# A change to a kernel

A Trainium2 kernel in raw Bass. Each change is traced through the code before it is run; then its result is given, and at the end why.

## The inputs

The reference program's inputs, by name, type and shape:

~~~text
x: float32 [4, 1024, 256]
ctx_1024: float32 [4, 77, 256]
L0_xattn_Wq: float32 [256, 1024]
L0_xattn_bq: float32 [1024]
L0_xattn_Wk: float32 [256, 1024]
L0_xattn_bk: float32 [1024]
L0_xattn_Wv: float32 [256, 1024]
L0_xattn_bv: float32 [1024]
L0_xattn_Wo: float32 [1024, 256]
L0_xattn_bo: float32 [256]
L0_xattn_gamma: float32 [256]
L0_xattn_beta: float32 [256]
L0_ffn_Wg: float32 [256, 32]
L0_ffn_W1: float32 [32, 256, 128]
L0_ffn_W2: float32 [32, 128, 256]
L0_ffn_W3: float32 [32, 256, 128]
L0_ffn_Ws1: float32 [256, 256]
L0_ffn_Ws2: float32 [256, 256]
L0_ffn_Ws3: float32 [256, 256]
~~~

## The kernel

This version passes the check below. Parts that the changes do not touch are left out, as marked.

~~~python
from contextlib import ExitStack
import concourse.bass as bass
from concourse import mybir
F32 = mybir.dt.float32
BF16 = mybir.dt.bfloat16
U8 = mybir.dt.uint8
I32 = mybir.dt.int32
U32 = mybir.dt.uint32
ALU = mybir.AluOpType
ACT = mybir.ActivationFunctionType
AX = mybir.AxisListType.X
P = 128
BANK = 512
# ... lines 14 to 16 left out
def attention_moe_kernel(nc, x, ctx, Wq, bq, Wk, bk, Wv, bv, Wo, bo, gamma, beta,
                         Wg, W1, W2, W3, Ws1, Ws2, Ws3, out):
    B, S, D = x.shape
    SK = ctx.shape[1]
    HD = Wq.shape[1]
    DH = 64
    NH = HD // DH
    E, _, H = W1.shape
    HS = Ws1.shape[1]
    TOPK = 4
    EPS_LN, EPS_ATT = 1e-5, 1e-3
    T = B * S
    KC = D // P
    HP = HD // P
    HK = NH * SK
    CK = (HK + P - 1) // P
    HKP = CK * P
    BK = B * SK
    HB = BANK // SK
    SB = -(-NH // HB)
    TG = 4
    GT = TG * P
    NT = T // P
    NG = NT // TG
    CAP = 4 * T * TOPK // E
# ... lines 42 to 44 left out
    ROW = D + 2 * E
    Y_AT, W_AT = D, D + E
# ... lines 47 to 57 left out
    MID = NG // 2
# ... lines 59 to 64 left out
    xn2T_d = nc.dram_tensor("xn2T_d", [NG, P, KC * GT], F32, kind="Internal").ap()
    x2_d = nc.dram_tensor("x2_d", [T, D], F32, kind="Internal").ap()
    y_d = nc.dram_tensor("y_d", [YROWS, D], F32, kind="Internal").ap()
    with ExitStack() as stack:
        def sb(name, shape, dt=F32, scope=stack):
            return scope.enter_context(nc.sbuf_tensor(name, shape, dt))
# ... lines 71 to 77 left out
        A = avo[:, :, 0:KC * HK].rearrange("p b (k n) -> p k b n", k=KC)
        VO = avo[:, :, KC * HK:AVO].rearrange("p b (c n) -> p b c n", c=CK)
# ... lines 80 to 84 left out
        before = sb("before", [P, P], BF16)
        onesb = sb("onesb", [P, P], BF16)
        iota_e = sb("iota_e", [P, E])
        region = sb("region", [P, E])
        region0 = sb("region0", [P, E])
# ... lines 90 to 93 left out
        ln1 = sb("ln1", [P, NT, 2])
        ln1g = sb("ln1g", [P, 2, TG, 2])
        wg = sb("wg", [P, KC, E])
        ws13 = sb("ws13", [P, KC, 2 * HS])
        ws2 = sb("ws2", [P, KC, D])
        gamma_b = sb("gamma_b", [P, D])
        beta_b = sb("beta_b", [P, D])
        zero = sb("zero", [P, D])
        filler = sb("filler", [P, ROW])
# ... lines 103 to 108 stand in the diff
        wk_sb = sb("wk_sb", [P, KC, HD], scope=p0)
        wv_sb = sb("wv_sb", [P, KC, HD], scope=p0)
        wo_sb = sb("wo_sb", [P, HP, D], scope=p0)
        NB = 3 * HP + KC
        bias_rows = sb("bias_rows", [NB, P], scope=p0)
        biasT = sb("biasT", [P, NB], scope=p0)
# ... lines 115 to 121 left out
        voT = sb("voT", [P, B, HKP], scope=p0)
        st1 = sb("st1", [P, NT, 6], scope=p0)
        mv1 = sb("mv1", [P, NT, 2], scope=p0)
        nw1 = sb("nw1", [P, 4, NT], scope=p0)
        p0.close()
        xin = sb("xin", [P, TG, D])
# ... lines 128 to 134 stand in the diff
        count = sb("count", [P, E])
        fill_at = sb("fill_at", [P, E], I32)
        nblk_i = sb("nblk_i", [P, 2, E], I32)
        nblk = sb("nblk", [P, E])
        upto = sb("upto", [P, E, E])
        blocks_upto = sb("blocks_upto", [P, E])
# ... lines 141 to 148 left out
        nmax = sb("nmax", [P, 2, NH], scope=p1)
        ssum = sb("ssum", [P, 2, NH], scope=p1)
# ... lines 151 to 154 left out
        x2 = sb("x2", [P, 2, TG, D], scope=p1)
        rows = sb("rows", [P, 2, TG, ROW], scope=p1)
# ... lines 157 to 162 left out
        nw3 = sb("nw3", [P, 4, TG], scope=p1)
        nmr3 = sb("nmr3", [P, TG], scope=p1)
        logits = sb("logits", [P, TG, E], scope=p1)
# ... lines 166 to 168 left out
        lexp = sb("lexp", [P, TG, E], scope=p1)
# ... lines 170 to 176 left out
        pos = sb("pos", [P, TG, E], scope=p1)
# ... lines 178 to 183 left out
        slot = sb("slot", [P, 2, TG, TOPK], U32, scope=p1)
# ... lines 185 to 191 left out
        eo = sm[:, :, :].rearrange("p i n -> p (i n)")[:, 0:NX * D].rearrange("p (q d) -> p q d", q=NX)
        yrow = sb("yrow", [P, NX], U32)
        base = sb("base", [P, NT, D])
        final_at = RING * TOPK * TG * D
        gate_at = final_at + RING * TG * D
        assert gate_at + 2 * KC * GT <= E * EW
        ysum = big[:, 0:final_at].rearrange("p (i k t d) -> p i k t d", i=RING, k=TOPK, t=TG)
# ... lines 199 to 204 stand in the diff
        def bank(i, n=1):
            return psum[:, i * BANK:(i + n) * BANK]
        scores_ps, pt_ps, o_ps, m_ps = bank(0, 3), bank(3, 3), bank(6), bank(7)
        def head_scores(h0, h1):
            at = h0 // HB * BANK + h0 % HB * SK
            return scores_ps[:, at:at + (h1 - h0) * SK]
        s = {n: sem(n) for n in """consts_raw consts upto_raw upto_ready
# ... lines 212 to 214 left out
            xn_ready xt_psum xnT_sbuf scores_psum nmax_ready exped inverted probs_ready
            pt_psum pT_sbuf out_psum res_ready res_stats mv2_ready scaled_ready ln2_step xb_ready x2_ready
            x2_stats mv3_ready ln3_step nmr3_ready rows_ready xn2T_psum xn2T_sbuf xn2T_stored
            logits_psum logits_sbuf lmax_ready lshifted lexped lsum_ready linv_ready prob_ready top_ready topi_ready
            topf_ready onehot_ready mask_ready gsum_ready earlier_ready prefix_psum pos_sbuf valid_ready base_ready
# ... lines 220 to 226 left out
        lists_ready = [sem(f"lists_ready{p}") for p in range(2)]
        x2_stored = [sem(f"x2_stored{p}") for p in range(2)]
        ld_xg = [sem(f"ld_xg{p}") for p in range(2)]
        ld_x = [sem(f"ld_xblk{i}") for i in range(NX)]
        scattered = [sem(f"scattered{i}") for i in range(NX)]
        ld_x2g = [sem(f"ld_x2g{p}") for p in range(2)]
        base_stored = [sem(f"base_stored{p}") for p in range(2)]
# ... lines 234 to 236 left out
        def wait(eng, name, n):
            if not isinstance(n, int) or n > 0:
                eng.wait_ge(s[name] if isinstance(name, str) else name, n)
# ... lines 240 to 249 left out
        def ago(j, p, d):
            return j + (p - d) // 2, (p - d) % 2
        def live(j, p):
            return not isinstance(j, int) or 0 <= 2 * j + p < NG
        def tile_ago(j, p, t, d):
            return (*ago(j, p, -((t - d) // TG)), (t - d) % TG)
        def num(j, p, t=None):
            return j * 2 + p if t is None else j * (2 * TG) + (p * TG + t)
        def wrap(n, size):
            return n % size
        def phase1(eng, step, first=1):
# ... lines 261 to 266 stand in the diff
                        step(j, p, t)
        def drain(step, first, last):
            for n in range(first, last + 1):
                step(NG // 2 + n // (2 * TG), n // TG % 2, n % TG)
        def turns(eng, stages, order, n, load_turn=None):
# ... lines 272 to 311 left out
        def p0_moved(eng, *qs):
            for e in ("act", "dve"):
                last = max((moved_by[e].index(q) for q in qs if mover[q] == e), default=None)
                if last is not None:
                    eng.wait_ge(s["p0_" + e], last + 1)
# ... lines 317 to 322 left out
        def phase1_over(eng):
            for p in range(2):
                eng.wait_ge(lists_ready[p], 16 * TG * TOPK * NG // 2)
                eng.wait_ge(x2_stored[p], 16 * NG // 2)
            eng.wait_ge(s["xn2T_stored"], 16 * NG)
            eng.wait_ge(s["weights_ready"], NG)
# ... lines 329 to 331 left out
        def _(sp):
# ... lines 333 to 352 left out
            def load_x(j, p, t):
                sp.dma_start(xin[:, t, :], xt[bass.ds(wrap(num(j, p, t), NT) * P, P), :]).then_inc(ld_xin[t], 16)
# ... lines 355 to 369 left out
            def step(j, p, t):
                jn, pn = ago(j, p, -1)
# ... lines 372 to 377 left out
                if t == 2 and live(j, p):
                    wait(sp, "x2_ready", num(*ago(j, p, 1)) * TG)
                    sp.dma_start(xres[:, p, :, :], xt[bass.ds(num(j, p) * GT, GT), :]
                                 .rearrange("(t p) d -> p t d", p=P)).then_inc(ld_xres[p], 16)
                if t == 3 and live(*ago(j, p, 1)):
                    jh, ph = ago(j, p, 1)
                    wait(sp, "x2_ready", (num(jh, ph) + 1) * TG)
                    sp.dma_start(x2_d[bass.ds(num(jh, ph) * GT, GT), :].rearrange("(t p) d -> p t d", p=P),
                                 x2[:, ph, :, :]).then_inc(x2_stored[ph], 16)
                if t == 1 and live(*ago(j, p, 2)):
                    jh, ph = ago(j, p, 2)
                    wait(sp, "xn2T_sbuf", (num(jh, ph) + 1) * 2)
                    sp.dma_start(xn2T_d[bass.ds(num(jh, ph), 1), :, :].rearrange("o p n -> (o p) n"),
                                 xn2T[:, :, :].rearrange("p k n -> p (k n)")).then_inc(s["xn2T_stored"], 16)
            for p in range(2):
                for t in range(TG):
                    step(0, p, t)
            with sp.Fori(1, NG // 2 - 1) as j:
                for p in range(2):
                    for t in range(TG):
# ... lines 398 to 419 stand in the diff
            for t in range(TG):
                sp.wait_ge(ld_xin[t], 16 * (NG + 1))
# ... lines 422 to 438 stand in the diff
                sp.reg_load(fill_from, fill_at[0:1, e:e + E // 4])
# ... lines 440 to 448 stand in the diff
            first_row = [sp.alloc_register(f"first_row{q}") for q in range(NX)]
            def load_turn(i):
                sp.reg_load(first_row, tab[0:1, bass.ds(i * NX, NX)])
                for q in range(NX):
                    at = sp.snap(first_row[q], min_val=0, max_val=DUMMY)
                    wait(sp, "eo_ready", (i - 1) * NX + (q + 1))
# ... lines 455 to 461 stand in the diff
                sp.wait_ge(base_stored[p], 16 * MID // 2)
            for g in range(MID, NG):
                sp.dma_start(xg_end[g - MID], xn2T_d[g:g + 1, :, :].rearrange("o p (k n) -> (o p) k n", k=KC)
                             ).then_inc(ld_xg_end, 16)
            with sp.Fori(1, NG + 1) as i:
                load_turn(i)
                sp.dma_start(base[:, bass.ds((i - 1) * TG, TG), :], x2_d[bass.ds((i - 1) * GT, GT), :]
                             .rearrange("(t p) d -> p t d", p=P)).then_inc(s["ld_base"], 16)
            with sp.Fori(NG + 1, TURNS) as i:
# ... lines 471 to 474 left out
            def load_y(g):
                wait(sp, "ysum_step", (g - RING + 1) * TOPK)
# ... lines 477 to 479 left out
            def store_final(g):
                wait(sp, "ysum_step", (g + 1) * TOPK)
# ... lines 482 to 489 left out
            for p in range(RING):
                sp.wait_ge(stored[p], 16 * NG // RING)
        @block.gpsimd
        def _(pool):
# ... lines 494 to 510 left out
            for rows_sb, at in ((filler, YPAIRS), (dummy_rows, YPAIRS + E * P)):
                pool.iota(rows_sb[:, Y_AT:W_AT], [[P, E]], base=at, channel_multiplier=1, **kw).then_inc(s["consts_raw"], 1)
# ... lines 513 to 525 left out
            def step(j, p, t):
# ... lines 527 to 537 left out
                if t < 3 and live(*ago(j, p, 3)):
# ... lines 539 to 544 left out
                    for i in range(*((0, 4), (4, 10), (10, 16))[t]):
                        tt, k = i // TOPK, i % TOPK
# ... lines 547 to 564 left out
        def p0_copy(eng, dst, src, bias=None):
# ... lines 566 to 598 left out
        def _(act):
# ... lines 600 to 606 left out
            def norm_x(j, p, t):
                wait(act, "ln1g_ready", num(j, p) + 1)
                wait(act, "res_ready", num(j, p, t) + (1 - TG))
                wait(act, ld_xin[t], (num(j, p) + 1) * 16)
                nc.scalar.activation(xn[:, t, :], xin[:, t, :], ACT.Identity, scale=ln1g[:, p, t, 0:1],
                                     bias=ln1g[:, p, t, 1:2]).then_inc(s["xn_ready"], 1)
            def move_xnT(j, p, t):
                wait(act, "scores_psum", (num(j, p, t) - 1) * SB)
                wait(act, "xt_psum", num(j, p, t) + 1)
                nc.scalar.activation(xnT[:, t % 2, :, :].rearrange("p k n -> p (k n)"), pt_ps[:, HKP:HKP + D], ACT.Copy
                                     ).then_inc(s["xnT_sbuf"], 1)
            def move_xn2T(jh, ph, half):
                g = num(jh, ph)
                wait(act, "xn2T_stored", g * 16)
                wait(act, "xn2T_psum", g * 2 + (half + 1))
                nc.scalar.activation(xn2T[:, :, half * 2 * P:(half + 1) * 2 * P],
                                     m_ps.rearrange("p (k n) -> p k n", k=KC), ACT.Copy).then_inc(s["xn2T_sbuf"], 1)
            act.wait_ge(s["p0_psum"], number[("v", HP - 1)] + 1)
            norm_x(0, 0, 0)
# ... lines 626 to 696 stand in the diff
                    shared_silu(g, c)
            phase1_over(act)
            act.wait_ge(s["tab_ready"], 2)
            def silu(b, q, _):
                wait(act, "eh_ready", b - 1)
                wait(act, "eh_psum", b + 1)
                nc.scalar.activation(eg[:, q % 2, :], bank(2 + q % 2)[:, 0:H], ACT.Silu).then_inc(s["eg_ready"], 1)
            def move_eo(b, q, e):
                x = q % NX
                wait(act, scattered[x], (b - x) * (16 // NX))
                nc.scalar.activation(yrow[:, x:x + 1], xblk[:, x, bass.ds(e + Y_AT, 1)], ACT.Copy
                                     ).then_inc(s["yrow_ready"], 1)
                wait(act, "eo_psum", b + 1)
                nc.scalar.activation(eo[:, x, :], bank(6 + q % 2)[:, 0:D], ACT.Copy,
                                     scale=xblk[:, x, bass.ds(e + W_AT, 1)]).then_inc(s["eo_ready"], 1)
# ... lines 712 to 715 left out
        def rsqrt(dve, name, base, var, eps, w):
            def after(i):
                dve.wait_ge(s[name], base + i)
            nc.vector.tensor_scalar(w[:, 0, :], var, eps, None, ALU.add).then_inc(s[name], 1)
# ... lines 720 to 723 left out
            nc.vector.tensor_scalar(w[:, 2, :].bitcast(I32), w[:, 1, :].bitcast(I32), -1.0, float(RSQRT_SEED),
                                    ALU.mult, ALU.add).then_inc(s[name], 1)
# ... lines 726 to 735 left out
        def _(dve):
# ... lines 737 to 804 left out
            def second_scale(jh, ph):
                g = num(jh, ph)
                wait(dve, "mv2_ready", (g + 1) * TG)
                rsqrt(dve, "ln2_step", g * RSQRT_OPS, mv2[:, :, 1], EPS_ATT, nw2)
            def residual(jh, ph):
                g = num(jh, ph)
                wait(dve, "xb_ready", g + 1)
                wait(dve, "ln2_step", (g + 1) * RSQRT_OPS)
                for t in range(TG):
                    wait(dve, "scaled_ready", g * TG + (t + 1))
                    wait(dve, x2_stored[ph], jh * 16)
                    wait(dve, "rows_ready", (g - 1) * TG)
                    nc.vector.scalar_tensor_tensor(x2[:, ph, t, :], scaled[:, t, :], nw2[:, 2, t:t + 1],
                                                   xres[:, ph, t, :], ALU.mult, ALU.add).then_inc(s["x2_ready"], 1)
            def third_norm(jh, ph):
                g = num(jh, ph)
                for t in range(TG):
                    wait(dve, "x2_ready", g * TG + (t + 1))
                    nc.vector.bn_stats(st3[:, t, :], x2[:, ph, t, :]).then_inc(s["x2_stats"], 1)
                x2_stats_due((g + 1) * TG)
                for t in range(TG):
                    nc.vector.bn_aggr(mv3[:, t, :], st3[:, t, :]).then_inc(s["mv3_ready"], 1)
            def third_scale(jh, ph):
                g = num(jh, ph)
                wait(dve, "rows_ready", g * TG)
                wait(dve, "mv3_ready", (g + 1) * TG)
                rsqrt(dve, "ln3_step", g * RSQRT_OPS, mv3[:, :, 1], EPS_LN, nw3)
                wait(dve, "ln3_step", (g + 1) * RSQRT_OPS)
                nc.vector.scalar_tensor_tensor(nmr3[:, :], mv3[:, :, 0], -1.0, nw3[:, 2, :], ALU.mult, ALU.mult
                                               ).then_inc(s["nmr3_ready"], 1)
            def over_e(a):
                return a.unsqueeze(2).to_broadcast([P, TG, E])
            def shift_logits(jh, ph):
                g = num(jh, ph)
                wait(dve, "logits_sbuf", g + 1)
                nc.vector.tensor_reduce(lmax[:, :], logits[:, :, :], AX, ALU.max).then_inc(s["lmax_ready"], 1)
                wait(dve, "lmax_ready", g + 1)
                nc.vector.tensor_tensor(lexp[:, :, :], logits[:, :, :], over_e(lmax[:, :]), ALU.subtract
                                        ).then_inc(s["lshifted"], 1)
            def choose(jh, ph):
                g = num(jh, ph)
                wait(dve, "lexped", g + 1)
                nc.vector.tensor_reduce(lsum[:, :], lexp[:, :, :], AX, ALU.add).then_inc(s["lsum_ready"], 1)
                wait(dve, "lsum_ready", g + 1)
                nc.vector.reciprocal(linv[:, :], lsum[:, :]).then_inc(s["linv_ready"], 1)
                wait(dve, "linv_ready", g + 1)
                nc.vector.tensor_tensor(prob[:, :, :], lexp[:, :, :], over_e(linv[:, :]), ALU.mult
                                        ).then_inc(s["prob_ready"], 1)
                probs_due(g + 1)
                for t in range(TG):
                    nc.vector.max(top[:, t, :], prob[:, t, :]).then_inc(s["top_ready"], 1)
                tops_due((g + 1) * TG)
                for t in range(TG):
                    nc.vector.max_index(topi[:, t, :], top[:, t, :], prob[:, t, :]).then_inc(s["topi_ready"], 1)
            def mark(jh, ph):
                g = num(jh, ph)
                wait(dve, "topi_ready", (g + 1) * TG)
                nc.vector.tensor_copy(topf[:, :, :], topi[:, :, 0:TOPK]).then_inc(s["topf_ready"], 1)
                wait(dve, "topf_ready", g + 1)
                nc.vector.tensor_tensor(onehot[:, :, :, :].rearrange("p t k e -> p (t k) e"),
                                        iota_e[:, :].unsqueeze(1).to_broadcast([P, TG * TOPK, E]),
                                        topf[:, :, :].rearrange("p t k -> p (t k)").unsqueeze(2)
                                        .to_broadcast([P, TG * TOPK, E]), ALU.is_equal).then_inc(s["onehot_ready"], 1)
                wait(dve, "onehot_ready", g + 1)
                with nc.allow_low_precision(reason="sums of at most one 1"):
                    nc.vector.tensor_reduce(mask[:, :, :], onehot[:, :, :, :].rearrange("p t k e -> p t e k"), AX,
                                            ALU.add).then_inc(s["mask_ready"], 1)
                wait(dve, "mask_ready", g + 1)
                wait(dve, "prefix_psum", g)
                nc.vector.tensor_reduce(gsum[:, :], mask[:, :, :].rearrange("p t e -> p e t"), AX, ALU.add
                                        ).then_inc(s["gsum_ready"], 1)
                wait(dve, "gsum_ready", g + 1)
                nc.vector.tensor_tensor(before_sum[:, 1 - ph, :], before_sum[:, ph, :], gsum[:, :], ALU.add
                                        ).then_inc(s["earlier_ready"], 1)
            def label(jh, ph):
                g = num(jh, ph)
                wait(dve, "pair_ready", g)
                nc.vector.tensor_tensor(pairs_e[:, :, :, :].rearrange("p t k e -> p (t k) e"),
                                        onehot[:, :, :, :].rearrange("p t k e -> p (t k) e"),
                                        pair[:, :, :].rearrange("p t k -> p (t k)").unsqueeze(2)
                                        .to_broadcast([P, TG * TOPK, E]), ALU.mult).then_inc(s["pairs_e_ready"], 1)
                wait(dve, "pairs_e_ready", g + 1)
                nc.vector.tensor_scalar(pair[:, :, :], pair[:, :, :], float(GT), None, ALU.add).then_inc(s["pair_ready"], 1)
                wait(dve, lists_ready[ph], jh * (16 * TG * TOPK))
                with nc.allow_low_precision(reason="whole numbers, sums of one of them and zeros"):
                    nc.vector.tensor_reduce(rows[:, ph, :, Y_AT:W_AT],
                                            pairs_e[:, :, :, :].rearrange("p t k e -> p t e k"), AX, ALU.add
                                            ).then_inc(s["rows_of_y_ready"], 1)
                nc.vector.tensor_tensor(rows[:, ph, :, W_AT:ROW], prob[:, :, :], mask[:, :, :], ALU.mult
                                        ).then_inc(s["weights_ready"], 1)
            def place(jh, ph):
                g = num(jh, ph)
                wait(dve, "pos_sbuf", g + 1)
                nc.vector.tensor_scalar(valid[:, :, :], pos[:, :, :], float(CAP), None, ALU.is_lt
                                        ).then_inc(s["valid_ready"], 1)
                nc.vector.tensor_tensor(base_e[:, :, :], pos[:, :, :],
                                        region[:, :].unsqueeze(1).to_broadcast([P, TG, E]), ALU.add
                                        ).then_inc(s["base_ready"], 1)
                wait(dve, "base_ready", g + 1)
                nc.vector.tensor_tensor(slot_e[:, :, :], base_e[:, :, :], valid[:, :, :], ALU.mult
                                        ).then_inc(s["slot_e_ready"], 1)
                wait(dve, "slot_e_ready", g + 1)
                nc.vector.tensor_tensor(picked[:, :, :, :], onehot[:, :, :, :],
                                        slot_e[:, :, :].unsqueeze(2).to_broadcast([P, TG, TOPK, E]), ALU.mult
                                        ).then_inc(s["picked_ready"], 1)
                wait(dve, "picked_ready", g + 1)
                nc.vector.tensor_reduce(slotf[:, :, :], picked[:, :, :, :], AX, ALU.add).then_inc(s["slotf_ready"], 1)
                wait(dve, "slotf_ready", g + 1)
                nc.vector.tensor_scalar(slot[:, ph, :, :], slotf[:, :, :], trash_p[:, 0:1], None, ALU.add
                                        ).then_inc(s["slot_ready"], 1)
            def step(j, p, t):
                n = num(j, p, t)
                heads = "p (h k) -> p h k"
                g1, g2, g3 = (ago(j, p, d) for d in (1, 2, 3))
                if t == 1 and live(*g2):
                    shift_logits(*g2)
                if live(j, p):
                    wait(dve, "exped", (n - 1) * SB)
                    for i, (h0, h1) in enumerate(((0, 2 * HB), (2 * HB, NH))):
# ... lines 924 to 928 left out
                        nc.vector.tensor_reduce(mx.rearrange("p (b h) -> p b h", b=2) if i == 0 else mx, sc, AX, ALU.max,
                                                negate=True).then_inc(s["nmax_ready"], 1)
# ... lines 931 to 941 left out
                jm, pm, tm = tile_ago(j, p, t, 2)
                if live(jm, pm):
                    m = num(jm, pm, tm)
                    wait(dve, "scaled_ready", m + 1 - TG)
                    wait(dve, "out_psum", m + 1)
                    nc.vector.tensor_tensor(res[:, tm, :], o_ps[:, 0:D], xn[:, tm, :], ALU.add
                                            ).then_inc(s["res_ready"], 1)
                    wait(dve, "res_ready", m + 1)
                    nc.vector.bn_stats(st2[:, tm, :], res[:, tm, :]).then_inc(s["res_stats"], 1)
                if live(j, p):
                    wait(dve, "probs_ready", n - 1)
                    wait(dve, "exped", (n + 1) * SB)
                    nc.vector.reciprocal(sinv[:, t % 2, :], ssum[:, t % 2, :]).then_inc(s["inverted"], 1)
                if t == 1 and live(*g2):
                    mark(*g2)
                if t == 1 and live(*g1):
                    second_norm(*g1)
                if t == 2 and live(*g1):
                    third_norm(*g1)
# ... lines 961 to 967 stand in the diff
                sg_in, sh_out = (sg, sh) if g < MID else (sg_end, sh_end)
# ... lines 969 to 996 stand in the diff
            tab_op(nc.vector.tensor_copy(nblk[:, :], nblk_i[:, 1, :]))
            dve.wait_ge(s["upto_ready"], 1)
            tab_op(nc.vector.tensor_tensor(nupto[:, :, :], upto[:, :, :],
                                           nblk[:, :].unsqueeze(1).to_broadcast([P, E, E]), ALU.mult))
            tab_op(nc.vector.tensor_reduce(blocks_upto[:, :], nupto[:, :, :], AX, ALU.add))
            tab_op(nc.vector.tensor_tensor(past[:, :, :], blocks_upto[:, :].unsqueeze(1).to_broadcast([P, 2, E]),
                                           block_i[:, :].unsqueeze(2).to_broadcast([P, 2, E]), ALU.is_le))
            tab_op(nc.vector.tensor_tensor(pastn[:, :, :], past[:, :, :],
                                           nblk[:, :].unsqueeze(1).to_broadcast([P, 2, E]), ALU.mult))
            expert, first, at, row, row1, past_end, turn_e, turned = (tabw[:, i, :] for i in range(8))
            tab_op(nc.vector.tensor_reduce(expert, past[:, :, :], AX, ALU.add))
            tab_op(nc.vector.tensor_reduce(first, pastn[:, :, :], AX, ALU.add))
            tab_op(nc.vector.tensor_tensor(at, block_i[:, :], first, ALU.subtract))
            tab_op(nc.vector.tensor_scalar(row, expert, float(REG), None, ALU.mult))
# ... lines 1011 to 1023 left out
            nc.vector.tensor_copy(tab[:, :], o_ps[0:3, 0:BLOCKS]).then_inc(s["tab_ready"], 1)
# ... lines 1025 to 1046 left out
            def sum_group(g):
                p = g % RING
                wait(dve, ld_y[p], (g // RING + 1) * 16 * TOPK)
                flat = "p t d -> p (t d)"
                for k in range(TOPK):
                    if k:
                        wait(dve, "ysum_step", g * TOPK + k)
# ... lines 1054 to 1070 left out
        def _(pe):
            mm = nc.tensor.matmul
# ... lines 1073 to 1075 left out
            def product(q):
# ... lines 1077 to 1080 left out
                if kind == "ctx":
                    pe.wait_ge(s["ld_ctx"], 16)
                    for k in range(KC):
                        last = transpose(ps[:, k * SK:(k + 1) * SK], ctx_sb[:, q[1], k * P:(k + 1) * P])
                    return last
                if kind == "wq":
                    pe.wait_ge(s["ld_wq"], 16)
                    for k in range(KC):
                        last = transpose(ps[:, k * P:(k + 1) * P], wq_sb[:, k, q[1] * P:(q[1] + 1) * P])
                    return last
                if kind in "kv":
# ... lines 1092 to 1094 left out
                    for k in range(KC):
                        last = mm(ps[:, 0:BK], w_sb[:, k, q[1] * P:(q[1] + 1) * P], ctxT[:, k, :], start=k == 0,
                                  stop=k == KC - 1)
                    return last
                if kind == "a":
                    _, d, h = q
                    half = slice(h % 2 * DH, (h % 2 + 1) * DH)
# ... lines 1102 to 1105 left out
                if kind == "vo":
                    _, d, h = q
                    half = slice(h % 2 * DH, (h % 2 + 1) * DH)
# ... lines 1109 to 1115 left out
                for i in range(min(4, CK - c)):
                    last = transpose(ps[:, i * P:(i + 1) * P], voT[:, b, (c + i) * P:(c + i + 1) * P])
# ... lines 1118 to 1126 left out
            def transpose_x(j, p, t):
                wait(pe, "xn_ready", num(j, p, t) + 1)
                for k in range(KC):
                    last = transpose(pt_ps[:, HKP + k * P:HKP + (k + 1) * P], xn[:, t, k * P:(k + 1) * P])
# ... lines 1131 to 1134 left out
            def step(j, p, t):
                n = num(j, p, t)
                b = batch(j, p)
                if live(j, p):
                    wait(pe, "xnT_sbuf", n + 1)
                    for c in range(SB):
# ... lines 1141 to 1143 left out
                        for k in range(KC):
                            last = mm(head_scores(h0, h1), xnT[:, t % 2, k, :], A[:, k, bass.ds(b, 1), cols],
# ... lines 1146 to 1148 left out
                j2, p2 = ago(j, p, 2)
                def transpose_rows(jr, pr, half):
                    for tt in range(2):
                        for k in range(KC):
                            last = transpose(m_ps[:, (k * 2 + tt) * P:(k * 2 + tt + 1) * P],
                                             rows[:, pr, half * 2 + tt, k * P:(k + 1) * P])
                    last.then_inc(s["xn2T_psum"], 1)
                if t == 2 and live(j2, p2):
                    wait(pe, "earlier_ready", num(j2, p2))
                    wait(pe, "logits_sbuf", num(j2, p2) + 1)
                    wait(pe, "mask_ready", num(j2, p2) + 1)
                    for tt in range(TG):
# ... lines 1161 to 1164 left out
                        last = mm(counts, onesb[:, :], before_sum[:, p2, :], start=False, stop=True)
                    last.then_inc(s["prefix_psum"], 1)
                if t == 0 and live(j2, p2):
                    wait(pe, "pos_sbuf", num(j2, p2))
                    wait(pe, "rows_ready", num(j2, p2) * TG + 2)
                    transpose_rows(j2, p2, 0)
                jm, pm, tm = tile_ago(j, p, t, 1)
                jn, pn, tn = tile_ago(j, p, t, -1)
                if live(jn, pn) and live(j, p):
                    wait(pe, "pT_sbuf", (n - 1) * 3)
                    transpose_x(jn, pn, tn).then_inc(s["xt_psum"], 1)
                jo, po, to = tile_ago(j, p, t, 2)
                if live(jo, po):
                    m = num(jo, po, to)
                    wait(pe, "res_ready", m)
                    for c in range(CK):
                        if c % 4 == 0:
                            wait(pe, "pT_sbuf", m * 3 + (c // 4 + 1))
                        last = mm(o_ps[:, 0:D], pT[:, to % 2, c, :], VO[:, bass.ds(batch(jo, po), 1), c, :],
                                  start=c == 0, stop=c == CK - 1)
                    last.then_inc(s["out_psum"], 1)
                if t == 0 and live(j2, p2):
                    wait(pe, "xn2T_sbuf", num(j2, p2) * 2 + 1)
                    wait(pe, "rows_ready", num(j2, p2) * TG + 4)
                    transpose_rows(j2, p2, 1)
                if live(jm, pm):
                    m = num(jm, pm, tm)
                    wait(pe, "pT_sbuf", m * 3)
                    wait(pe, "xnT_sbuf", min(m + 3, NT + 1) if isinstance(m, int) else m + 3)
                    wait(pe, "probs_ready", m + 1)
                    for c in range(CK):
                        last = transpose(pt_ps[:, c * P:(c + 1) * P], sm[:, tm % 2, c * P:(c + 1) * P])
                        if c % 4 == 3 or c == CK - 1:
                            last.then_inc(s["pt_psum"], 1)
                if t == 0 and live(j2, p2):
                    wait(pe, "xn2T_sbuf", num(j2, p2) * 2 + 2)
                    for tt in range(TG):
                        for k in range(KC):
                            last = mm(m_ps[:, tt * E:(tt + 1) * E], xn2T[:, k, tt * P:(tt + 1) * P], wg[:, k, :],
                                      start=k == 0, stop=k == KC - 1)
                    last.then_inc(s["logits_psum"], 1)
            phase1(pe, step)
            drain(step, 0, 1)
            pe.wait_ge(s["exped"], NT * SB)
            pe.wait_ge(s["pT_sbuf"], NT * 3)
            pe.wait_ge(s["xnT_sbuf"], NT + 1)
            def s_up(g, c):
                if g < MID:
                    wait(pe, ld_xg[g % 2], g // 2 * 16 + 16)
# ... lines 1214 to 1220 stand in the diff
                                  start=k == 0, stop=k == KC - 1)
                last.then_inc(s["s_psum"], 1)
            def s_down(g):
                wait(pe, "s_gated", g * 2 + 2)
                hT = sh if g < MID else sh_end
                for t in range(TG):
                    if t % 2 == 0:
                        wait(pe, "z_added", (g - 1) * 2 + (t // 2 + 1))
                    for c in range(KC):
                        last = mm(bank(4 + t // 2)[:, t % 2 * D:(t % 2 + 1) * D], hT[:, c, t * P:(t + 1) * P],
# ... lines 1231 to 1250 stand in the diff
                last = transpose(o_ps[0:3, n * P:n * P + size], tabf[0:size, n, :])
            last.then_inc(s["tab_psum"], 1)
            s_up(3, 0)
            s_down(2)
            s_up(3, 1)
# ... lines 1256 to 1258 left out
            pe.wait_ge(s["z_added"], 2 * MID)
            def block_T(b, q, _):
# ... lines 1261 to 1263 left out
                for k in range(KC):
                    last = transpose(bank(q % 2)[:, k * P:(k + 1) * P], xblk[:, x, k * P:(k + 1) * P])
                last.then_inc(s["xbT_psum"], 1)
            def block_up(b, q, e):
                wait(pe, "eh_ready", b - 1)
                wait(pe, "xbT_sbuf", b + 1)
                for k in range(KC):
                    last = mm(bank(2 + q % 2)[:, 0:2 * H], xbT[:, q % 2, k, :],
                              ew[:, bass.ds(e, 1), k * 2 * H:(k + 1) * 2 * H], start=k == 0, stop=k == KC - 1)
                last.then_inc(s["eh_psum"], 1)
# ... lines 1274 to 1311 left out
~~~

## The check

Each version is built for the chip and then run in the instruction-level simulator with its race detector on. The run must end, and the outputs must be finite and agree with the reference within bounds. A version can fail by a data race, a semaphore race, a deadlock, NaN or inf, wrong values, a read of memory that it has not written, or a refusal by the build. The simulator fills memory that was never written with NaN and refuses most reads of bytes that still belong to an earlier tile.

## Change 1, to the kernel above

~~~diff
--- before.py
+++ after.py
@@ -103,6 +103,7 @@
         dummy_rows = sb("dummy_rows", [P, ROW])
         pair = sb("pair", [P, TG, TOPK])
         before_sum = sb("before_sum", [P, 2, E], BF16)
+        early = sb("early", [P, 3, TG, D])
         p0 = ExitStack()
         ctx_sb = sb("ctx_sb", [SK, B, D], scope=p0)
         ctxT = sb("ctxT", [P, KC, BK], scope=p0)
@@ -128,7 +129,9 @@
         xn = sb("xn", [P, TG, D])
         sm = sb("sm", [P, 2, HKP])
         pT = sb("pT", [P, 2, CK, P])
-        x2g = (xin[:, :, :], xn[:, :, :])
+        as_k = "p t d -> p (t d)"
+        xg_mid = [early[:, i, :, :].rearrange(as_k).rearrange("p (k n) -> p k n", k=KC) for i in range(2)]
+        x2g = (xin[:, :, :], xn[:, :, :], early[:, 2, :, :], early[:, 0, :, :])
         xg = pT[:, :, 0:KC * TG, :].rearrange("p i (k c) n -> p i k (c n)", k=KC)
         sg = sm[:, 0, 0:KC * GT].rearrange("p (k n) -> p k n", k=KC)
         sh = sm[:, 1, 0:KC * GT].rearrange("p (k n) -> p k n", k=KC)
@@ -199,6 +202,8 @@
         final = big[:, final_at:gate_at].rearrange("p (i t d) -> p i t d", i=RING, t=TG)
         sg_end = big[:, gate_at:gate_at + KC * GT].rearrange("p (k n) -> p k n", k=KC)
         sh_end = big[:, gate_at + KC * GT:gate_at + 2 * KC * GT].rearrange("p (k n) -> p k n", k=KC)
+        xg_mid += [xg[:, 0, :, :], xg[:, 1, :, :]]
+        assert MID == len(x2g) == len(xg_mid)
         xg_end = [xg[:, 0, :, :], xg[:, 1, :, :]] + [x[:, :, :].rearrange("p t d -> p (t d)").rearrange("p (k n) -> p k n", k=KC)
                                                      for x in (xin, xn)]
         psum = stack.enter_context(nc.psum_tensor("psum", [P, 8 * BANK], F32))
@@ -261,6 +266,8 @@
             for g in range(2 * first):
                 for t in range(TG):
                     step(g // 2, g % 2, t)
+            if first == NG // 2:
+                return
             with eng.Fori(first, NG // 2) as j:
                 for p in range(2):
                     for t in range(TG):
@@ -398,22 +405,26 @@
                         step(j, p, t)
             for t in range(TG):
                 step(NG // 2 - 1, 0, t)
+            def load_xg(g):
+                sp.dma_start(xg_mid[g], xn2T_d[g:g + 1, :, :].rearrange("o p (k n) -> (o p) k n", k=KC)
+                             ).then_inc(ld_xg[g % 2], 16)
+            def load_x2g(g):
+                sp.dma_start(x2g[g], x2_d[g * GT:(g + 1) * GT, :].rearrange("(t p) d -> p t d", p=P)
+                             ).then_inc(ld_x2g[g % 2], 16)
+            sp.wait_ge(s["xn2T_stored"], 16 * MID)
+            for p in range(2):
+                sp.wait_ge(x2_stored[p], 16 * MID // 2)
+            load_xg(0)
+            load_xg(1)
+            load_x2g(2)
             sp.wait_ge(s["scores_psum"], (NT - 2 * TG) * SB)
             sp.wait_ge(s["out_psum"], NT - 2 * TG)
             for t in range(TG):
                 load_experts(EARLY + (MIDDLE - EARLY) * t // TG, EARLY + (MIDDLE - EARLY) * (t + 1) // TG, "weights")
                 step(NG // 2 - 1, 1, t)
-            def load_xg(g):
-                wait(sp, "s_psum", (g - 1) * 2)
-                sp.dma_start(xg[:, g % 2, :, :], xn2T_d[g:g + 1, :, :].rearrange("o p (k n) -> (o p) k n", k=KC)
-                             ).then_inc(ld_xg[g % 2], 16)
-            def load_x2g(g):
-                wait(sp, base_stored[g % 2], g // 2 * 16)
-                sp.dma_start(x2g[g % 2], x2_d[g * GT:(g + 1) * GT, :].rearrange("(t p) d -> p t d", p=P)
-                             ).then_inc(ld_x2g[g % 2], 16)
             def store_base(g):
                 wait(sp, "z_added", (g + 1) * 2)
-                sp.dma_start(x2_d[g * GT:(g + 1) * GT, :].rearrange("(t p) d -> p t d", p=P), x2g[g % 2]
+                sp.dma_start(x2_d[g * GT:(g + 1) * GT, :].rearrange("(t p) d -> p t d", p=P), x2g[g]
                              ).then_inc(base_stored[g % 2], 16)
             drain(step, 0, 1)
             sp.wait_ge(s["out_psum"], NT)
@@ -422,17 +433,17 @@
             sp.wait_ge(s["xn_ready"], NT + 2)
             sp.wait_ge(s["xt_psum"], NT + 1)
             sp.wait_ge(s["res_ready"], NT)
-            for p in range(2):
-                sp.wait_ge(x2_stored[p], 16 * (NG // 2 - p))
-            sp.wait_ge(s["xn2T_stored"], 16 * (NG - 1))
+            for g in range(2, MID):
+                sp.wait_ge(ld_xg[g % 2], 16)
+                load_xg(g)
             for g in range(2):
-                load_xg(g)
                 load_x2g(g)
             sp.wait_ge(s["scores_psum"], NT * SB)
             load_experts(MIDDLE, E, "weights")
+            sp.wait_ge(s["s_psum"], 2)
+            sp.wait_ge(ld_x2g[1], 16)
+            load_x2g(3)
             drain(step, 2, 2 * TG - 1)
-            load_xg(2)
-            load_xg(3)
             sp.wait_ge(s["fill_ready"], 1)
             fill_from = [sp.alloc_register(f"fill{k}") for k in range(E // 4)]
             for e in range(0, E, E // 4):
@@ -440,9 +451,6 @@
                 for r in fill_from:
                     at = sp.snap(r, min_val=0, max_val=DUMMY - P)
                     sp.dma_start(lists[bass.ds(at, P), :], filler[:, :]).then_inc(s["filled"], 16)
-            for g in range(2):
-                store_base(g)
-                load_x2g(g + 2)
             sp.wait_ge(s["filled"], 16 * E)
             sp.wait_ge(s["dummy_filled"], 16)
             sp.wait_ge(s["tab_ready"], 1)
@@ -455,7 +463,7 @@
                     sp.dma_start(xblk[:, q, :], lists[bass.ds(at, P), :]).then_inc(ld_x[q], 16)
             phase1_over(sp)
             load_turn(0)
-            for g in range(2, MID):
+            for g in range(MID):
                 store_base(g)
             sp.wait_ge(s["s_psum"], 2 * MID)
             for p in range(2):
@@ -626,71 +634,90 @@
             norm_x(0, 0, 1)
             phase0_over(act)
             move_xnT(0, 0, 0)
+            def take_pos(jr, pr):
+                g = num(jr, pr)
+                wait(act, "slot_e_ready", g)
+                wait(act, "prefix_psum", g + 1)
+                nc.scalar.activation(pos[:, :, :].rearrange("p t e -> p (t e)"), m_ps[:, 0:TG * E], ACT.Copy
+                                     ).then_inc(s["pos_sbuf"], 1)
+            def take_logits(jr, pr):
+                g = num(jr, pr)
+                wait(act, "lshifted", g)
+                wait(act, "logits_psum", g + 1)
+                nc.scalar.activation(logits[:, :, :].rearrange("p t e -> p (t e)"), m_ps[:, 0:TG * E], ACT.Copy
+                                     ).then_inc(s["logits_sbuf"], 1)
+            def exp_logits(jr, pr):
+                wait(act, "lshifted", num(jr, pr) + 1)
+                nc.scalar.activation(lexp[:, :, :], lexp[:, :, :], ACT.Exp).then_inc(s["lexped"], 1)
+            def make_rows(jr, pr):
+                for tt in range(TG):
+                    wait(act, lists_ready[pr], jr * (16 * TG * TOPK))
+                    wait(act, "nmr3_ready", num(jr, pr) + 1)
+                    nc.scalar.activation(rows[:, pr, tt, 0:D], x2[:, pr, tt, :], ACT.Identity,
+                                         scale=nw3[:, 2, tt:tt + 1], bias=nmr3[:, tt:tt + 1]
+                                         ).then_inc(s["rows_ready"], 1)
+            def exp_scores(j, p, t):
+                n = num(j, p, t)
+                wait(act, "inverted", n - 1)
+                wait(act, "pt_psum", (n - 1) * 3)
+                for h in range(NH):
+                    if h % HB == 0:
+                        wait(act, "nmax_ready", n * 2 + (1 if h < 2 * HB else 2))
+                    last = nc.scalar.activation(sm[:, t % 2, h * SK:(h + 1) * SK], head_scores(h, h + 1), ACT.Exp,
+                                                bias=nmax[:, t % 2, h:h + 1], accum_out=ssum[:, t % 2, h:h + 1])
+                    if h % HB == HB - 1 or h == NH - 1:
+                        last.then_inc(s["exped"], 1)
+            def move_pT(j, p, t):
+                m = num(j, p, t)
+                for c in range(0, CK, 4):
+                    wait(act, "out_psum", m - 1)
+                    wait(act, "pt_psum", m * 3 + (c // 4 + 1))
+                    k = min(4, CK - c)
+                    nc.scalar.activation(pT[:, t % 2, c:c + k, :].rearrange("p c n -> p (c n)"),
+                                         pt_ps[:, c * P:(c + k) * P], ACT.Copy).then_inc(s["pT_sbuf"], 1)
             def step(j, p, t):
-                jh, ph = ago(j, p, 1)
-                j2, p2 = ago(j, p, 2)
-                if t == 3 and live(j2, p2):
-                    wait(act, "slot_e_ready", num(j2, p2))
-                    wait(act, "prefix_psum", num(j2, p2) + 1)
-                    nc.scalar.activation(pos[:, :, :].rearrange("p t e -> p (t e)"), m_ps[:, 0:TG * E], ACT.Copy
-                                         ).then_inc(s["pos_sbuf"], 1)
-                if t == 0 and live(j2, p2):
-                    move_xn2T(j2, p2, 0)
+                g1, g2 = ago(j, p, 1), ago(j, p, 2)
                 jn, pn, tn = tile_ago(j, p, t, -1)
+                jm, pm, tm = tile_ago(j, p, t, 1)
+                jx, px, tx = tile_ago(j, p, t, -2)
+                if t == 3 and live(*g2):
+                    take_pos(*g2)
+                if t == 0 and live(*g2):
+                    move_xn2T(*g2, 0)
                 if live(j, p) and live(jn, pn):
                     move_xnT(jn, pn, tn)
-                if t == 1 and live(j2, p2):
-                    wait(act, "lshifted", num(j2, p2) + 1)
-                    nc.scalar.activation(lexp[:, :, :], lexp[:, :, :], ACT.Exp).then_inc(s["lexped"], 1)
+                if t == 1 and live(*g2):
+                    exp_logits(*g2)
                 if live(j, p):
-                    n = num(j, p, t)
-                    wait(act, "inverted", n - 1)
-                    wait(act, "pt_psum", (n - 1) * 3)
-                    for h in range(NH):
-                        if h % HB == 0:
-                            wait(act, "nmax_ready", n * 2 + (1 if h < 2 * HB else 2))
-                        last = nc.scalar.activation(sm[:, t % 2, h * SK:(h + 1) * SK], head_scores(h, h + 1), ACT.Exp,
-                                                    bias=nmax[:, t % 2, h:h + 1], accum_out=ssum[:, t % 2, h:h + 1])
-                        if h % HB == HB - 1 or h == NH - 1:
-                            last.then_inc(s["exped"], 1)
-                if t == 0 and live(j2, p2):
-                    move_xn2T(j2, p2, 1)
-                jm, pm, tm = tile_ago(j, p, t, 1)
+                    exp_scores(j, p, t)
+                if t == 0 and live(*g2):
+                    move_xn2T(*g2, 1)
                 if live(jm, pm):
-                    m = num(jm, pm, tm)
-                    for c in range(0, CK, 4):
-                        wait(act, "out_psum", m - 1)
-                        wait(act, "pt_psum", m * 3 + (c // 4 + 1))
-                        k = min(4, CK - c)
-                        nc.scalar.activation(pT[:, tm % 2, c:c + k, :].rearrange("p c n -> p (c n)"),
-                                             pt_ps[:, c * P:(c + k) * P], ACT.Copy).then_inc(s["pT_sbuf"], 1)
-                jx, px, tx = tile_ago(j, p, t, -2)
+                    move_pT(jm, pm, tm)
                 if live(jx, px):
                     norm_x(jx, px, tx)
-                if t == 0 and live(j2, p2):
-                    wait(act, "lshifted", num(j2, p2))
-                    wait(act, "logits_psum", num(j2, p2) + 1)
-                    nc.scalar.activation(logits[:, :, :].rearrange("p t e -> p (t e)"), m_ps[:, 0:TG * E], ACT.Copy
-                                         ).then_inc(s["logits_sbuf"], 1)
-                if t == 3 and live(jh, ph):
-                    for tt in range(TG):
-                        wait(act, lists_ready[ph], jh * (16 * TG * TOPK))
-                        wait(act, "nmr3_ready", num(jh, ph) + 1)
-                        nc.scalar.activation(rows[:, ph, tt, 0:D], x2[:, ph, tt, :], ACT.Identity,
-                                             scale=nw3[:, 2, tt:tt + 1], bias=nmr3[:, tt:tt + 1]
-                                             ).then_inc(s["rows_ready"], 1)
-            phase1(act, step)
+                if t == 0 and live(*g2):
+                    take_logits(*g2)
+                if t == 3 and live(*g1):
+                    make_rows(*g1)
+            phase1(act, step, NG // 2)
             drain(step, 0, 1)
             def shared_silu(g, c):
                 wait(act, "s_gated", (g - 1) * 2 + (c + 1))
                 wait(act, "s_psum", g * 2 + (c + 1))
                 nc.scalar.activation((sg if g < MID else sg_end)[:, c, :], bank(c), ACT.Silu).then_inc(s["s_silu"], 1)
             act.wait_ge(s["pt_psum"], NT * 3)
+            take_pos(NG // 2 - 1, 0)
             shared_silu(0, 0)
             shared_silu(0, 1)
-            drain(step, 2, TG + 1)
+            last_group = NG // 2 - 1, 1
+            make_rows(*last_group)
+            move_xn2T(*last_group, 0)
+            move_xn2T(*last_group, 1)
+            take_logits(*last_group)
+            exp_logits(*last_group)
             shared_silu(1, 0)
-            drain(step, TG + 2, 2 * TG - 1)
+            take_pos(*last_group)
             shared_silu(1, 1)
             for g in range(2, MID):
                 for c in range(KC):
@@ -961,7 +988,7 @@
                 if t == 3 and live(*g2):
                     label(*g2)
             phase1(dve, step, 2)
-            drain(step, 0, 2)
+            drain(step, 0, 1)
             def shared_gate(g, c):
                 wait(dve, "z_psum", g * 2)
                 wait(dve, "s_silu", g * 2 + (c + 1))
@@ -969,28 +996,38 @@
                 nc.vector.tensor_tensor(sh_out[:, c, :], sg_in[:, c, :], bank(2 + c), ALU.mult).then_inc(s["s_gated"], 1)
             def add_shared(g):
                 if g < MID:
-                    wait(dve, ld_x2g[g % 2], g // 2 * 16 + 16)
+                    wait(dve, ld_x2g[g % 2], 32 if g != 1 else 16)
                 for half in range(2):
                     wait(dve, "z_psum", g * 2 + (half + 1))
-                    to = x2g[g % 2][:, 2 * half:2 * half + 2, :] if g < MID else base[:, g * TG + 2 * half:g * TG + 2 * half + 2, :]
+                    to = x2g[g][:, 2 * half:2 * half + 2, :] if g < MID else base[:, g * TG + 2 * half:g * TG + 2 * half + 2, :]
                     to = to.rearrange("p t d -> p (t d)")
                     nc.vector.tensor_tensor(to, to, bank(4 + half), ALU.add).then_inc(s["z_added"], 1)
+            before_last, last_group = (NG // 2 - 1, 0), (NG // 2 - 1, 1)
+            second_scale(*last_group)
+            residual(*last_group)
+            third_norm(*last_group)
+            third_scale(*last_group)
+            label(*before_last)
+            place(*before_last)
             dve.wait_ge(s["pt_psum"], NT * 3)
             shared_gate(0, 0)
             shared_gate(0, 1)
-            drain(step, 3, TG + 1)
-            shared_gate(1, 0)
-            add_shared(0)
-            drain(step, TG + 2, 2 * TG)
+            shift_logits(*last_group)
+            choose(*last_group)
+            mark(*last_group)
             tab_ops = [0]
             def tab_op(ins):
                 ins.then_inc(s["tab_step"], 1)
                 tab_ops[0] += 1
                 dve.wait_ge(s["tab_step"], tab_ops[0])
+            dve.wait_ge(s["count_psum"], 1)
+            tab_op(nc.vector.tensor_scalar(count[:, :], o_ps[:, 0:E], float(CAP), None, ALU.min))
+            nc.vector.tensor_tensor(fill_at[:, :], count[:, :], region0[:, :], ALU.add).then_inc(s["fill_ready"], 1)
+            label(*last_group)
+            place(*last_group)
+            shared_gate(1, 0)
+            add_shared(0)
             tab_op(nc.vector.memset(tabp[:, :], 0))
-            dve.wait_ge(s["count_psum"], 1)
-            tab_op(nc.vector.tensor_scalar(count[:, :], m_ps[:, 0:E], float(CAP), None, ALU.min))
-            nc.vector.tensor_tensor(fill_at[:, :], count[:, :], region0[:, :], ALU.add).then_inc(s["fill_ready"], 1)
             tab_op(nc.vector.tensor_scalar(nblk_i[:, 0, :], count[:, :], float(P - 1), None, ALU.add))
             tab_op(nc.vector.tensor_scalar(nblk_i[:, 1, :], nblk_i[:, 0, :], P.bit_length() - 1, None,
                                            ALU.logical_shift_right))
@@ -1214,7 +1251,7 @@
                 else:
                     wait(pe, ld_xg_end, 16 * (NG - MID))
                 wait(pe, "s_gated", (g - 1) * 2 + (c + 1))
-                xT = xg[:, g % 2, :, :] if g < MID else xg_end[g - MID]
+                xT = xg_mid[g] if g < MID else xg_end[g - MID]
                 for n in range(2):
                     for k in range(KC):
                         last = mm(bank(2 * n + c), ws13[:, k, n * HS + c * P:n * HS + (c + 1) * P], xT[:, k, :],
@@ -1231,20 +1268,21 @@
                                   ws2[:, c, :], start=c == 0, stop=c == KC - 1)
                     if t % 2:
                         last.then_inc(s["z_psum"], 1)
+            drain(step, 2, 2)
             s_up(0, 0)
             s_up(0, 1)
-            drain(step, 2, TG)
+            drain(step, 3, TG)
             s_up(1, 0)
             s_down(0)
             drain(step, TG + 1, 2 * TG - 1)
             pe.wait_ge(s["earlier_ready"], NG)
-            pe.wait_ge(s["pos_sbuf"], NG)
-            mm(m_ps[:, 0:E], onesb[:, :], before_sum[:, NG % 2, :], start=True, stop=True).then_inc(s["count_psum"], 1)
+            pe.wait_ge(s["res_ready"], NT)
+            mm(o_ps[:, 0:E], onesb[:, :], before_sum[:, NG % 2, :], start=True, stop=True
+               ).then_inc(s["count_psum"], 1)
             s_up(1, 1)
             s_up(2, 0)
             s_down(1)
             s_up(2, 1)
-            pe.wait_ge(s["res_ready"], NT)
             pe.wait_ge(s["tab_step"], TAB_OPS)
             for n in range(2):
                 size = min(P, BLOCKS - n * P)
~~~

### Trace

**Step 1. The diff in order.**
- New SBUF buffer `early [P, 3, TG, D]`.
- `x2g` grows to four entries: `xin`, `xn`, `early` 2, `early` 0. `xg_mid` holds `early` 0, `early` 1 and both halves of `xg` (which is `pT`).
- `phase1` returns before its `Fori` when `first == NG // 2`.
- SP: `load_xg` and `load_x2g` are hoisted and lose their inner waits. Loads 0, 1 and x2 2 come early. The waits on `x2_stored` and `xn2T_stored` are replaced, and `store_base` moves.
- ACT: the body is split into functions, `phase1(act, step, NG // 2)` replaces `phase1(act, step)`, and the drain is written out by hand.
- DVE: the drain is written out, the `ld_x2g` thresholds change, and `count` is read from `o_ps`.
- PE: `xT = xg_mid[g]`, the drain split moves, and the count product goes to bank 6 (`o_ps`) behind `res_ready`.

**Step 2. Shapes and sizes.** `assert MID == len(x2g) == len(xg_mid)` requires MID = 4, so NG = 8, TG = 4 and NT = 32. Two D-wide slices of `bank(4 + t // 2)` give 2D ≤ 512. `xg_mid` views TG·D elements as KC·GT = (D/128)·512 = 4D, which matches TG·D = 4D. At D = 256, `early` is 12 KiB per partition. The SBUF total cannot be formed, since many allocations are left out.

**Step 3. Early loads on SP.** Do groups 0 to 3 exist in DRAM when loaded? The code sits after `step(3, 0, t)`, by which point stores of `xn2T` 0 to 4 have been issued. `sp.wait_ge(s["xn2T_stored"], 64)` needs four of them. Could store 4's partial increments fill in for store 3? Store 4 follows `xn2T_sbuf` 10, and `move_xn2T` for group 4 first waits `xn2T_stored` 64, so store 4 is issued only after the first four have landed. For `x2_stored[p]` ≥ 32, the third store of each parity follows `residual`, which waits `jh * 16` = 32. Both thresholds are exact.

**Step 4. Load semaphores.** `ld_xg[0]` carries loads 0 then 2, and load 2 is issued after `sp.wait_ge(ld_xg[g % 2], 16)`; parity 1 is alike. `ld_x2g[0]` carries loads 2 and 0, and `add_shared` waits 32 for either. `ld_x2g[1]` carries load 1 and then load 3, with a wait of 16 between. The Trainium skill's DMA page warns about two DMAs in flight on one semaphore; the only such pair is consumed at the full 32. Load 3 overwrites `early` 0, last read by `s_up(0, 1)`, and `sp.wait_ge(s["s_psum"], 2)` covers that.

**Step 5. Count product in bank 6.** `pe.wait_ge(s["res_ready"], NT)` closes the reads of `o_ps`. The DVE read of the count precedes the later `tab_step` operations, and PE waits for `TAB_OPS` before transposing into `o_ps`. `count` and the `memset` swap places, so the number of `tab_op` calls is unchanged. Dropping the `pos_sbuf` wait is harmless, because `place(*last_group)` waits `pos_sbuf` 8 ahead of the table operations.

**Step 6. Order of the handwritten drains.** ACT `take_pos(3, 0)` needs `prefix_psum` 7, which comes from PE `drain(step, 2, 2)`, ahead of `s_up(0, 0)`. That PE step needs `mask_ready` 7, from DVE's `mark` at drain step 1. `make_rows(*last_group)` needs `nmr3_ready` 8, from `third_scale`, which DVE issues before `shared_gate(0, 0)`. PE's prefix for group 7 needs `mark(*last_group)`, which is ahead of DVE's `count_psum` wait. No cycle appears in the printed drain code.

**Step 7. ACT's phase 1, fully unrolled.** Does calling `step` with integers give the same instructions as the loop did? The predicate is `return not isinstance(j, int) or 0 <= 2 * j + p < NG`. Inside `Fori` it is always true, so lookahead work past the end ran as well. With integers it is bounded.
- First trips: the prologue issues `norm_x` for tiles 0 and 1 and `move_xnT` for tile 0. Step 0 then issues `move_xnT` 1 and `norm_x` 2. Counts are `xn_ready` 3, `xnT_sbuf` 2.
- Middle trip, tile 15, (1, 1, 3): `tile_ago(..., -2)` gives (2, 0, 1), which is live, so `norm_x` 17 runs. Same as before.
- Tile 29: `norm_x` 31 runs, making `xn_ready` 32.
- Tile 30, (3, 1, 2): `tile_ago(3, 1, 2, -2)` takes -((2+2)//4) = -1, so `ago(3, 1, -1)` = (4, 0). Then 2·4+0 = 8 < 8 is false, and `norm_x` for tile 32 is skipped.
- Tile 31: `norm_x` for tile 33 is skipped, and (jn, pn) = (4, 0) also skips `move_xnT` for tile 32.

The final counts are `xn_ready` = 32 and `xnT_sbuf` = 32. The old `Fori` reached 34 and 33.

**Step 8. Who waits for the missing counts?** PE still uses `phase1(pe, step)`, whose `Fori(1, 4)` covers the last group with a non-integer j. At tile 31, `if live(jn, pn) and live(j, p)` is true, so it runs `transpose_x` for tile 32, with `wait(pe, "xn_ready", num(j, p, t) + 1)`: num = 4·8+0 = 32, so the threshold is 33. ACT's other possible source is its `drain(step, 0, 1)`: there j = 4, so `live(jx, px)` and `live(j, p)` are both false. No printed ACT line supplies the 33rd increment, and the handwritten tail has no `norm_x`.

PE therefore stops at tile 31, ahead of the products for tiles 29 to 31 that follow in its stream. `out_psum` stays below NT and `pt_psum` below NT·3, so ACT's drain and `act.wait_ge(s["pt_psum"], NT * 3)` cannot finish either. Separately, `sp.wait_ge(s["xn_ready"], NT + 2)` needs 34 and `pe.wait_ge(s["xnT_sbuf"], NT + 1)` needs 33, both out of reach. Those constants confirm that the two surplus normalisations and the surplus move were part of the passing count.

**Step 9. Could something else be met first?** New accesses before tile 31 are only the SP loads into `early`, a fresh buffer, from DRAM whose stores are proven complete in step 3. ACT's waits inside the unrolled part keep their thresholds. No earlier race appears.

**Step 10. Weighing.** The shortfall in step 8 follows from printed lines and holds on every schedule. A space refusal cannot be excluded, but nothing printed points to it. The forecast is that PE waits for `xn_ready` 33 for ever and the run ends in a deadlock.

Verdict before the run: it deadlocks (chance of passing: 3 in 100).

### Result

The version deadlocked.

~~~text
DeadlockException: Deadlock detected!
simulate(): machine quiescent with 13 timeline(s) still parked — deadlock:
  The program has branches, so an instruction said to be still to come may never run.
  Core 0: PE is stuck at I-7628 (Matmult, kernel.py:1112): xn_ready (Sem132) is 32 and must be >= 33. Everything found on this core that adds to it has run; ACT I-2992 (Activation, kernel.py:619) is the last in program order.
  Core 0: DVE is stuck at I-5452 (TensorTensor, kernel.py:974): out_psum (Sem142) is 29 and must be >= 30. PE I-7114 (Matmult, kernel.py:1220) adds 1 on each pass of its loop, and PE is stuck in that loop at I-7628; 9 more instructions would add to it.
  Core 0: PL is stuck at I-1315 (TensorTensor, kernel.py:538): inverted (Sem138) is 31 and must be >= 32. DVE I-4878 (Reciprocal, kernel.py:981) adds 1 on each pass of its loo
~~~

## Trying a fix

Step 8 found it: the message's `xn_ready` 32 against 33 is PE's surplus transpose, unfed since `phase1(act, step, NG // 2)` made both lookahead guards integer tests. ACT must supply two `norm_x` and one `move_xnT`; guarding by the current tile keeps the unrolling and every consumer.

~~~diff
--- before.py
+++ after.py
@@ -685,5 +685,5 @@
                 if t == 0 and live(*g2):
                     move_xn2T(*g2, 0)
-                if live(j, p) and live(jn, pn):
+                if live(j, p):
                     move_xnT(jn, pn, tn)
                 if t == 1 and live(*g2):
@@ -695,5 +695,5 @@
                 if live(jm, pm):
                     move_pT(jm, pm, tm)
-                if live(jx, px):
+                if live(j, p):
                     norm_x(jx, px, tx)
                 if t == 0 and live(*g2):
~~~

Tiles 30 and 31 again issue `norm_x` for tiles 32 and 33, and tile 31 issues `move_xnT` for tile 32, so `xn_ready` reaches 34 and `xnT_sbuf` 33. The drains issue neither. The surplus calls wait for `ln1g_ready` 9 and `ld_xin` 144, likely still supplied as in the passing kernel. The greater risk is a second fault in the handwritten drains or early loads, which the deadlock hid; their printed order shows no cycle. Chance of passing: 84 in 100.

The patched version passed the check.

The pass confirms the cause: with the surplus calls issued, every wait is met, and the forecast's worry about the hidden drains and early loads did not come true on the simulator (the patched version was not run on a chip). The patch cures the fault and gives up no part of the change, since ACT stays unrolled. Neither hunk was tested alone. Dropping the surplus work and its counts, on PE, SP and wherever else they are waited for, was another place to mend (not run).

## Why change 1 failed

A wait for a count can be met only if the instructions issued supply that many increments. The rule comes from the code's counts and the message. Before the change, ACT's last trips ran in `Fori`, where `not isinstance(j, int)` made `live` true, so the work past the last tile was issued. The Trainium skill's page on debugging hangs lists unsatisfiable semaphore waits as a cause, so a chip would hang too (not run).

The trace in hindsight. The forecast was right. Step 8 decided it, using the counts of step 7.

Step 5 has a false reason: "`place(*last_group)` waits `pos_sbuf` 8 ahead of the table operations". The first table operation, the `tab_op` that computes `count`, is issued before `place(*last_group)`. Dropping PE's `pos_sbuf` wait is safe because the count product moved from `m_ps` to `o_ps`, where `res_ready` NT guards it.

The pass of the patched version, which keeps the new loads, drains and bank 6 product, supports the closures of steps 3 to 6 on the simulator only. It also settles step 2's open space total: the build accepts it.

To carry over. When a loop with a run-time index is unrolled on one engine, recount its semaphore increments over the last iterations wherever a guard treats integer indices differently, and compare them with the waits of engines that keep the loop.
